# A change to a kernel

A Trainium2 kernel in raw Bass. Each change is traced through the code before it is run; then its result is given, and at the end why.

## The inputs

From the reference program:

~~~python
kernel_name = 'mk_sandwich_d1_jaxref_r8_119b2f'
~~~

The reference program's inputs, by name, type and shape:

~~~text
L0_attn_x_bld: float32 [4, 1024, 128]
L0_attn_Wq: float32 [128, 16, 64]
L0_attn_Wkv_down: float32 [128, 32]
L0_attn_Wk_up: float32 [32, 16, 64]
L0_attn_Wv_up: float32 [32, 16, 64]
L0_attn_Wout: float32 [16, 64, 128]
L0_ffn_ln1_g: float32 [128]
L0_ffn_ln1_b: float32 [128]
L0_ffn_Wqkv: float32 [128, 384]
L0_ffn_Wproj: float32 [128, 128]
L0_ffn_ln2_g: float32 [128]
L0_ffn_ln2_b: float32 [128]
L0_ffn_Wgate: float32 [128, 8]
L0_ffn_W1: float32 [8, 128, 512]
L0_ffn_b1: float32 [8, 512]
L0_ffn_W2: float32 [8, 512, 128]
L0_ffn_b2: float32 [8, 128]
~~~

## The kernel

This version passes the check below. Parts that the changes do not touch are left out, as marked.

~~~python
from contextlib import ExitStack
import concourse.bass as bass
from concourse import mybir
F32 = mybir.dt.float32
F32R = mybir.dt.float32r
BF16 = mybir.dt.bfloat16
U32 = mybir.dt.uint32
ALU = mybir.AluOpType
ACT = mybir.ActivationFunctionType
AX = mybir.AxisListType
P = 128
BANK = 512
BATCH, SEQ, DIM = 4, 1024, 128
TOK = BATCH * SEQ
BLOCKS = TOK // P
SB = SEQ // P
CHUNKS = SEQ // BANK
CB = BANK // P
HEADS, LATENT, KDIM = 16, 32, 64
GROUP = 4
GROUPS = HEADS // GROUP
# ... lines 22 to 24 left out
EXPERTS, HIDDEN, TOPK = 8, 512, 2
CAPACITY = 2 * TOK // EXPERTS
EPS = 1e-5
MASKED = -2.0 ** 126
STACK = 96
ROWS = STACK + 2
RING = 4
UNITS = 12 * GROUP
M_ITEMS = 24
M_PASS = 4 * (M_ITEMS + 2) + 2
class Tally:
    def __init__(self, sem, start=0, per=0):
        self.sem, self.start, self.per = sem, start, per
        self.base, self.n = start, 0
    def turn(self, i):
        self.base, self.n = self.start + i * self.per, 0
    def next(self, k=1):
        self.n += k
        return self.base + self.n
def key_blocks(c):
    return [(kb, max(0, kb - CB * c) * P) for kb in range(CB * (c + 1))]
def max_items():
# ... lines 47 to 88 stand in the diff
        self.scores_ready = sem(f"{name}_scores_ready")
# ... lines 90 to 97 stand in the diff
def build(nc, t, dump=None):
    with ExitStack() as ctx:
        tensors = {}
        def sb(name, shape, dt=F32, scope=ctx):
            tensors[name] = scope.enter_context(nc.sbuf_tensor(name, shape, dt))
            return tensors[name]
        def sem(name):
            return ctx.enter_context(nc.semaphore(name))
        tile_ps = ctx.enter_context(nc.psum_tensor("tile_ps", [P, 2, 2 * BANK], F32))
        score_ps = ctx.enter_context(nc.psum_tensor("score_ps", [P, 2, BANK], F32))
# ... lines 108 to 119 stand in the diff
        mean_var = sb("mean_var", [P, BLOCKS, 2])
        var_eps = sb("var_eps", [P, BLOCKS])
# ... lines 122 to 124 left out
        both = ctx.enter_context(ExitStack())
        q_stack = sb("q_stack", [P, RING, GROUP, SEQ], F32R, both)
# ... lines 127 to 133 stand in the diff
            xn_t = sb("xn_t", [P, TOK], F32, first)
            k_stack1 = sb("k_stack1", [P, RING, SEQ], F32R, first)
            v_blocks1 = sb("v_blocks1", [P, RING, SB, LATENT], F32, first)
# ... lines 137 to 140 left out
            attended = sb("attended", [P, GROUPS, SEQ], F32, first)
            down3 = sb("down3", [P, 3, LATENT], F32, first)
            absorbed_q = sb("absorbed_q", [P, HEADS * LATENT], F32, first)
            absorbed_o = sb("absorbed_o", [P, GROUPS, DIM], F32, first)
# ... lines 145 to 152 left out
        with ExitStack() as between:
# ... lines 154 to 159 left out
            qk_high = sb("qk_high", [P, 2, SEQ], F32R, between)
            qk_low = sb("qk_low", [P, 2, SEQ], F32R, between)
        k_stack2 = sb("k_stack2", [P, RING, GROUP, SEQ], F32R, second)
# ... lines 163 to 168 stand in the diff
        h2_t = sb("h2_t", [P, 2, SEQ], F32, last_part)
        ROUTE = [P, BLOCKS, EXPERTS]
# ... lines 171 to 204 left out
        w_loaded, consts, ones_rows = sem("w_loaded"), sem("consts"), sem("ones_rows")
# ... lines 206 to 209 left out
        a1 = Layer("a1", KDIM ** -0.5, True, LATENT, 3 * GROUP + 2, sem)
        a2 = Layer("a2", HD2 ** -0.5, False, HD2 + 1, 9, sem)
        a1.k_stack, a1.v_blocks = k_stack1, v_blocks1
# ... lines 213 to 225 stand in the diff
        h2_ready, logits_ready = sem("h2_ready"), sem("logits_ready")
        exp_in, exp_out, mask_ready, count_ready = sem("exp_in"), sem("exp_out"), sem("mask_ready"), sem("count_ready")
# ... lines 228 to 236 left out
        def passes(eng, do):
            with eng.Fori(0, BATCH - 1) as i:
                do(i, False)
            do(BATCH - 1, True)
# ... lines 241 to 263 stand in the diff
                for k in range(TOPK):
                    pool.indirect_dma_start(
# ... lines 266 to 276 left out
        def _(sp):
            for b in range(BATCH):
                sp.dma_start(x[:, blocks_of(b), :], tokens(t["x"], b)).then_inc(x_in[b], 16)
                if b == 0:
                    sp.dma_start(wq_raw, t["wq"].rearrange("d h k -> d (h k)")).then_inc(w_loaded, 16)
                    sp.dma_start(wk_raw, t["wk"].rearrange("c h k -> c (h k)")).then_inc(w_loaded, 16)
                    sp.dma_start(wv_raw, t["wv"].rearrange("c h k -> c (h k)")).then_inc(w_loaded, 16)
# ... lines 284 to 291 stand in the diff
                    sp.dma_start(q_stack[STACK + part:STACK + part + 1, r, :, :].bitcast(F32)
                                 .rearrange("p h (n q) -> p (h n) q", q=P),
                                 max_rows[n * part:n * (part + 1), :].bitcast(F32)).then_inc(a.max_in[r], 16)
            def slots_of(a, stack_in):
                tile_done = Tally(a.tile_done, 2, a.pass_tiles)
                for g in range(2):
                    if a.queries:
                        sp.wait_ge(a.tile_done, tile_done.next())
                    stack_in(g, 0)
                sp.wait_ge(a.tile_done, tile_done.next(M_ITEMS + 1))
                max_rows_in(a, 0)
# ... lines 303 to 320 stand in the diff
                for j in range(GROUP):
                    rows = slice(LATENT * j, LATENT * (j + 1))
                    for part, src in enumerate((q_high, q_high, q_low)):
                        sp.dma_start(q_stack[LATENT * part:LATENT * (part + 1), g, j, :].bitcast(F32),
                                     src[rows, :].bitcast(F32)).then_inc(done, 16)
# ... lines 326 to 328 left out
            def stack_in2(g, b):
                done = a2.stack_in[g]
                sp.wait_ge(qk_stored, 16 * 4 * BATCH)
                heads = slice(GROUP * g, GROUP * (g + 1))
# ... lines 333 to 345 left out
            for b in range(BATCH):
                sp.wait_ge(x1_ready, SB * (b + 1))
                sp.dma_start(tokens(x1_dram, b), x[:, blocks_of(b), :]).then_inc(x1_stored, 16)
                for w, dram in enumerate((q_dram, k_dram)):
                    sp.wait_ge(mid_dve, 2 * b + w + 1)
                    for low, src in enumerate((qk_high, qk_low)):
# ... lines 352 to 363 stand in the diff
                sp.dma_start(slots_in[CAPACITY * e:CAPACITY * (e + 1), :].rearrange("(p n) d -> p (n d)", p=P),
                             zeros[:]).then_inc(zeroed, 16)
# ... lines 366 to 395 left out
        def _(act):
# ... lines 397 to 402 left out
            def copy(out, src):
                return act.activation(out, src, ACT.Copy)
# ... lines 405 to 418 left out
            for j in range(GROUP):
                rows, col = slice(LATENT * j, LATENT * (j + 1)), BANK * (j % 2)
# ... lines 421 to 425 left out
            for b in range(BATCH):
                act.wait_ge(pre_ready, n + 1)
                copy(latent[0:STACK, SEQ * b:SEQ * (b + 1)], tile_ps[0:STACK, n % 2, :]).then_inc(high_written, 1)
                n += 1
            drain(latent_rows[:].rearrange("p n c -> p (n c)"), tile_ps[:, n % 2, :])
# ... lines 431 to 452 stand in the diff
                for _ in range(3):
                    square_root(b)
                act.wait_ge(mid_ready, 7 * b + 1)
                copy(h_t[:, b % 2, :], tile_ps[:, (7 * b) % 2, :]).then_inc(mid_act, 1)
# ... lines 457 to 482 left out
            for e in range(EXPERTS):
                act.wait_ge(w_in2[e % 2], 48 * (e // 2 + 1))
                for c in range(2):
                    for f in range(HIDDEN // P):
                        unit = 8 * e + 4 * c + f
# ... lines 488 to 491 left out
                                       bias=b1[:, e, f:f + 1]).then_inc(hid_done, 1)
            for b in range(BATCH):
# ... lines 494 to 501 stand in the diff
            for w, raw in enumerate((wk_raw, wv_raw)):
                for g in range(8):
                    at = (8 * w + g) * LATENT
# ... lines 505 to 507 left out
            for h in range(HEADS):
                k = slice(KDIM * (h % 2), KDIM * (h % 2 + 1))
                col = BANK * (h % 2) + LATENT * (h // 2)
# ... lines 511 to 528 left out
            for b in range(BATCH):
                pe.wait_ge(pre_done, n - 1)
                for c in range(CHUNKS):
                    at = SEQ * b + BANK * c
# ... lines 533 to 542 left out
            def attention(a):
                pe.sem_inc(a.quad_done, 2)
# ... lines 545 to 550 stand in the diff
                    pe.wait_ge(a.tile_done, tile_done.next())
                    tiles += 1
                    return tile_ps[:, (tiles - 1) % 2, :]
                def keys_of(r, h):
                    return a.k_stack[0:ROWS, r, :] if a.queries else a.k_stack[0:ROWS, r, h, :]
                def queries(g, b):
# ... lines 557 to 560 left out
                    last.then_inc(a.tile_ready, 1)
                def max_scores(r, heads, qb):
                    tile = next_tile()
                    keys = (qb + 1) * P
                    for at, h in enumerate(heads):
# ... lines 566 to 575 stand in the diff
                    tile = next_tile()
                    pe.transpose(tile[:, 0:P], max_parts[:].rearrange("p a b -> p (a b)").bitcast(F32),
                                 ident[:]).then_inc(a.tile_ready, 1)
                def score(r, c, kb, off, h, unit):
                    pe.wait_ge(a.probs_ready, probs_ready.next())
# ... lines 581 to 595 stand in the diff
                                         probs[:, (GROUP * quad + h) % 8, off:],
                                         start=kb == 0, stop=True, skip_group_check=True)
                    return last
                def sums(kb, off, quad):
                    for h in range(GROUP):
                        last = pe.matmul(sum_ps[LATENT * h:LATENT * (h + 1), off:], ones[:, 0:LATENT],
                                         probs[:, (GROUP * quad + h) % 8, off:],
                                         start=kb == 0, stop=True, skip_group_check=True)
                    return last
                def turn(drained):
                    pe.wait_ge(a.chunk_free, drained)
                    tile = next_tile()
# ... lines 608 to 613 stand in the diff
                pe.wait_ge(a.stack_in[0], 16 * a.q_dmas)
                for heads, qb in max_items():
                    max_scores(0, heads, qb)
# ... lines 617 to 657 stand in the diff
            pe.wait_ge(a1.tile_done, 2 + A1_TILES)
# ... lines 659 to 666 left out
            for b in range(BATCH):
# ... lines 668 to 682 left out
                for w in range(2):
                    tile = mid_tile(b, 5 + w)
                    for m in range(SB):
# ... lines 686 to 693 stand in the diff
                    pb, pk = divmod(3 * b + k - 2, 3)
# ... lines 695 to 763 left out
        def _(dve):
# ... lines 765 to 789 left out
            def norm_apply(out, src, b, signal=None):
                for n in range(SB * b, SB * (b + 1)):
                    ins = dve.tensor_scalar(out[:, n, :], src[:, n, :], mean_var[:, n, 0:1], rstd[:, n:n + 1],
                                            ALU.subtract, ALU.mult)
                    if signal is not None:
# ... lines 795 to 811 stand in the diff
                norm_apply(xn, x, b, normed)
            for b in range(BATCH):
                dve.wait_ge(high_written, b + 1)
                rows = slice(LATENT, 2 * LATENT)
                dve.tensor_tensor(latent[rows, SEQ * b:SEQ * (b + 1)], tile_ps[rows, (8 + b) % 2, :],
                                  latent[rows, SEQ * b:SEQ * (b + 1)].bitcast(F32), ALU.subtract).then_inc(pre_done, 1)
# ... lines 818 to 829 stand in the diff
                    nonlocal tiles
                    dve.wait_ge(a.tile_ready, tile_ready.next())
                    tile_done.next()
                    tiles += 1
                    return tile_ps[:, (tiles - 1) % 2, :]
                def queries(last_use):
# ... lines 836 to 838 left out
                    dve.tensor_copy(q_high[:], tile).then_inc(a.high_ready, 1)
                    dve.wait_ge(a.high_ready, high_ready.next())
                    dve.tensor_tensor(q_low[:], tile, q_high[:].bitcast(F32), ALU.subtract).then_inc(a.tile_done, 1)
# ... lines 842 to 875 stand in the diff
                    dve.reciprocal(turn_inv[:], tile[:, :, :, HD2:HD2 + 1]).then_inc(a.inverse_ready, 1)
                    dve.wait_ge(a.inverse_ready, inverse_ready.next())
                    out = x[:, bass.ds(i * SB + CB * c, CB), P // GROUP * g:P // GROUP * (g + 1)]
                    for m in range(CB):
# ... lines 880 to 885 stand in the diff
                for heads, qb in max_items():
                    max_scores(heads, qb)
                max_to_rows(None)
                tile_ready.start += a.first_tiles
# ... lines 890 to 913 stand in the diff
            dve.wait_ge(a1.tile_done, 2 + A1_TILES)
            dve.memset(v_tokens[:], 1.0).then_inc(v_ones, 1)
            for b in range(BATCH):
                norm_stats(xn, b)
                norm_apply(xn, xn, b)
                part = blocks_of(b)
                dve.tensor_tensor(x[:, part, :], x[:, part, :], xn[:, part, :], ALU.add).then_inc(x1_ready, SB)
                dve.wait_ge(x1_ready, SB * (b + 1))
                norm_stats(x, b)
                norm_apply(xn, x, b)
# ... lines 924 to 930 stand in the diff
                shape = [P, SB, 2 * HEADS, HD2 // 2]
                cos, sin = (rope[:, k, :, :].unsqueeze(2).broadcast_to(shape) for k in range(2))
# ... lines 933 to 942 left out
                if b:
                    dve.wait_ge(qk_stored, 16 * 4 * b)
                for w in range(2):
                    dve.wait_ge(qk_rounded, 2 * b + w + 1)
# ... lines 947 to 961 stand in the diff
            link(ins)
            for b in range(BATCH):
                part = blocks_of(b)
                dve.wait_ge(post_ready, 3 * b + 2)
                tile = tile_ps[:, (3 * b + 1) % 2, :].rearrange("p (n o) -> p n o", o=DIM)
                dve.tensor_tensor(xn[:, part, :], tile, xn[:, part, :], ALU.add).then_inc(post_dve, 1)
# ... lines 968 to 974 stand in the diff
            dve.wait_ge(logits_ready, 1)
            logits = value_ps[:, 0:BLOCKS * EXPERTS].rearrange("p (n e) -> p n e", e=EXPERTS)
            link(dve.tensor_reduce(row_value[:], logits, AX.X, ALU.max))
            dve.tensor_tensor(r0, logits, wide(row_value[:]), ALU.subtract).then_inc(exp_in, 1)
# ... lines 979 to 1069 left out
~~~

## The check

Each version is built for the chip and then run in the instruction-level simulator with its race detector on. The run must end, and the outputs must be finite and agree with the reference within bounds. A version can fail by a data race, a semaphore race, a deadlock, NaN or inf, wrong values, a read of memory that it has not written, or a refusal by the build. The simulator fills memory that was never written with NaN and refuses most reads of bytes that still belong to an earlier tile.

## Change 1, to the kernel above

~~~diff
--- before.py
+++ after.py
@@ -47,42 +47,58 @@
     short = [((h, h + 1), qb) for qb in range(CB) for h in (0, 2)]
     long = [((h,), qb) for qb in range(CB, SB) for h in range(GROUP)]
     return short + long
-def slot_steps(next_max, sums, turns):
+def pass_steps(layer, last):
     quads = [(c, kb, off) for c in range(CHUNKS) for kb, off in key_blocks(c)]
-    steps, items, done = [], max_items() if next_max else [], 0
-    places = 2 * (len(quads) - 1)
-    for n, quad in enumerate(quads):
-        for h in range(GROUP):
-            steps.append(("score", (quad, h), n))
-            if n and h == 0:
-                steps.append(("values", quads[n - 1], n - 1))
-                if not sums and quads[n - 1][0] != quad[0]:
-                    steps.append(("normalise", quads[n - 1][0], None))
-            if n and h == 2 and sums:
-                steps.append(("sums", quads[n - 1], n - 1))
-                if quads[n - 1][0] != quad[0]:
-                    steps.append(("normalise", quads[n - 1][0], None))
-            if n > 1 and h == 3 and turns and quads[n - 2][0] != quads[n - 1][0]:
-                steps.append(("turn", quads[n - 2][0], None))
-            if h % 2:
-                place = 2 * n + h // 2 + 1
-                want = min(len(items), -(-place * len(items) // places))
-                steps += [("max", item, None) for item in items[done:want]]
-                done = want
-                if next_max and place == places:
-                    steps.append(("max rows", None, None))
-    steps.append(("values", quads[-1], len(quads) - 1))
-    if sums:
-        steps.append(("sums", quads[-1], len(quads) - 1))
-    steps.append(("normalise", CHUNKS - 1, None))
-    if turns:
-        steps.append(("turn", CHUNKS - 1, None))
+    steps, after = [], []
+    def finish(g, c):
+        if layer.sums:
+            return [(g, "inverse", (c, m), None) for m in range(CB)] + [(g, "scale", c, None)]
+        return [(g, "turn", c, None)]
+    for g in range(GROUPS):
+        if layer.queries and not (last and g >= 2):
+            steps.append((g, "queries", None, None))
+        next_max = not (last and g == GROUPS - 1)
+        items, done = max_items() if next_max else [], 0
+        places = 2 * (len(quads) - 1)
+        for n, quad in enumerate(quads):
+            for h in range(GROUP):
+                steps.append((g, "score", (quad, h), n))
+                if h % 2:
+                    place = 2 * n + h // 2 + 1
+                    want = min(len(items), -(-place * len(items) // places))
+                    for item in items[done:want]:
+                        steps.append((g, "max", item, None))
+                        steps += [after.pop(0)] if after else []
+                    done = want
+                    if not next_max and after:
+                        steps.append(after.pop(0))
+                    if next_max and place == places:
+                        steps.append((g, "max rows", None, None))
+                if h == 1 and n:
+                    steps.append((g, "values", quads[n - 1], n - 1))
+                if h == 2 and n:
+                    if layer.sums:
+                        steps.append((g, "sums", quads[n - 1], n - 1))
+                    if quads[n - 1][0] != quad[0]:
+                        steps.append((g, "drain", quads[n - 1][0], None))
+                        after = after + finish(g, quads[n - 1][0])
+        steps.append((g, "values", quads[-1], len(quads) - 1))
+        if layer.sums:
+            steps.append((g, "sums", quads[-1], len(quads) - 1))
+        steps.append((g, "drain", CHUNKS - 1, None))
+        steps += after
+        after = finish(g, CHUNKS - 1)
+    steps += after
+    if layer.queries:
+        steps += [(g, "project", half, None) for half in range(2)]
     return steps
+TILED = ("queries", "max", "max rows", "turn", "project")
 class Layer:
     def __init__(self, name, scale, sums, v_width, q_dmas, sem):
         self.scale, self.sums, self.turns, self.v_width, self.q_dmas = scale, sums, not sums, v_width, q_dmas
         self.queries = sums
-        self.pass_tiles = 4 * (M_ITEMS + 1) + (4 + 2 if sums else 8)
+        self.pass_tiles = sum(kind in TILED for _, kind, _, _ in pass_steps(self, False))
+        self.last_tiles = sum(kind in TILED for _, kind, _, _ in pass_steps(self, True))
         self.first_tiles = M_ITEMS + 1 + (2 if sums else 0)
         self.tile_ready = sem(f"{name}_tile_ready")
         self.tile_done = sem(f"{name}_tile_done")
@@ -90,8 +106,11 @@
         self.probs_ready = sem(f"{name}_probs_ready")
         self.quad_done = sem(f"{name}_quad_done")
         self.inverse_ready = sem(f"{name}_inverse_ready")
+        self.inverted = sem(f"{name}_inverted")
         self.chunk_free = sem(f"{name}_chunk_free")
         self.high_ready = sem(f"{name}_high_ready")
+        self.masked = sem(f"{name}_masked")
+        self.mask_turn = sem(f"{name}_mask_turn")
         self.parts_ready = sem(f"{name}_parts_ready")
         self.stack_in = [sem(f"{name}_stack_in{r}") for r in range(RING)]
         self.max_in = [sem(f"{name}_max_in{r}") for r in range(RING)]
@@ -108,12 +127,10 @@
         value_ps = ctx.enter_context(nc.psum_tensor("value_ps", [P, BANK], F32))
         sum_ps = ctx.enter_context(nc.psum_tensor("sum_ps", [P, BANK], F32))
         ident = sb("ident", [P, P])
-        ident_bf = sb("ident_bf", [P, P], BF16)
-        late_key = sb("late_key", [P, P], BF16)
-        late_key_t = sb("late_key_t", [P, P], BF16)
+        late_key = sb("late_key", [P, SEQ], BF16)
         upper = sb("upper", [P, P])
         ones = sb("ones", [P, P])
-        affine = sb("affine", [P, 4, DIM])
+        affine1 = sb("affine1", [P, 2, DIM])
         x = sb("x", [P, BLOCKS, DIM])
         xn = sb("xn", [P, BLOCKS, DIM])
         stats = sb("stats", [P, BLOCKS, 6])
@@ -127,7 +144,7 @@
         probs = sb("probs", [P, 8, BANK], F32, both)
         sum_inv = sb("sum_inv", [P, BANK], F32, both)
         turn_inv = sb("turn_inv", [P, CB, GROUP, 1], F32, both)
-        max_neg = sb("max_neg", [P, GROUP, SB], F32, both)
+        max_of = sb("max_of", [P, GROUP, SB], F32, both)
         max_parts = sb("max_parts", [P, 4, GROUP * SB], F32R, both)
         max_rows = sb("max_rows", [P, P], F32R, both)
         with ExitStack() as first:
@@ -163,6 +180,7 @@
         second.close()
         both.close()
         last_part = ctx.enter_context(ExitStack())
+        affine2 = sb("affine2", [P, 2, DIM], F32, last_part)
         wproj = sb("wproj", [P, DIM], F32, last_part)
         wgate = sb("wgate", [P, EXPERTS], F32, last_part)
         turned = sb("turned", [P, 2, SEQ], F32, last_part)
@@ -213,13 +231,13 @@
         a2.k_stack, a2.v_blocks = k_stack2, v_blocks2
         PRE_TILES = 13
         QUADS = 12
-        A1_TILES = a1.first_tiles + (BATCH - 1) * a1.pass_tiles + a1.pass_tiles - 2 - (M_ITEMS + 1)
-        A2_TILES = a2.first_tiles + BATCH * a2.pass_tiles - (M_ITEMS + 1)
+        A1_TILES, A2_TILES = (a.first_tiles + (BATCH - 1) * a.pass_tiles + a.last_tiles for a in (a1, a2))
         x1_ready, x1_stored, h_ready = sem("x1_ready"), sem("x1_stored"), sem("h_ready")
         mid_loaded = sem("mid_loaded")
         mid_ready, mid_act, mid_dve = sem("mid_ready"), sem("mid_act"), sem("mid_dve")
         qk_drained, qk_turned, qk_rounded = sem("qk_drained"), sem("qk_turned"), sem("qk_rounded")
         qk_stored = sem("qk_stored")
+        cleared = sem("cleared")
         v_ones, stack_cleared = sem("v_ones"), sem("stack_cleared")
         late_loaded = sem("late_loaded")
         post_ready, post_act, post_dve = sem("post_ready"), sem("post_act"), sem("post_dve")
@@ -241,23 +259,45 @@
         @block.gpsimd
         def _(pool):
             pool.memset(ident[:], 0.0).then_inc(consts, 1)
-            pool.memset(ident_bf[:], 0.0).then_inc(consts, 1)
             pool.memset(late_key[:], 0.0).then_inc(consts, 1)
-            pool.memset(late_key_t[:], 0.0).then_inc(consts, 1)
             pool.memset(upper[:], 1.0).then_inc(consts, 1)
             pool.memset(ones[:], 1.0).then_inc(consts, 1)
-            pool.wait_ge(consts, 6)
-            for m in (ident, ident_bf):
-                pool.affine_select(out=m[:], in_=m[:], compare_op=ALU.not_equal, fill=1.0, base=0,
-                                   pattern=[[-1, P]], channel_multiplier=1).then_inc(consts, 1)
-            pool.affine_select(out=late_key[:], in_=late_key[:], compare_op=ALU.is_ge, fill=MASKED, base=0,
+            pool.wait_ge(consts, 4)
+            pool.affine_select(out=ident[:], in_=ident[:], compare_op=ALU.not_equal, fill=1.0, base=0,
                                pattern=[[-1, P]], channel_multiplier=1).then_inc(consts, 1)
-            pool.affine_select(out=late_key_t[:], in_=late_key_t[:], compare_op=ALU.is_ge, fill=MASKED,
-                               base=0, pattern=[[1, P]], channel_multiplier=-1).then_inc(consts, 1)
+            diagonal = late_key[:, SEQ - P:]
+            pool.affine_select(out=diagonal, in_=diagonal, compare_op=ALU.is_ge, fill=MASKED, base=0,
+                               pattern=[[-1, P]], channel_multiplier=1).then_inc(consts, 1)
             pool.affine_select(out=upper[:], in_=upper[:], compare_op=ALU.is_ge, fill=0.0,
                                base=0, pattern=[[1, P]], channel_multiplier=-1).then_inc(consts, 1)
-            pool.wait_ge(consts, 11)
+            pool.wait_ge(consts, 7)
             pool.memset(latent[STACK:P, :].bitcast(F32), 1.0).then_inc(ones_rows, 1)
+            def mask(a):
+                probs_ready = Tally(a.probs_ready, 2, UNITS * GROUPS)
+                turns = Tally(a.masked, 0, SB * GROUPS)
+                def slots(i, last):
+                    probs_ready.turn(i)
+                    for g, kind, what, quad in pass_steps(a, last):
+                        if kind != "score" or what[1] < GROUP - 1:
+                            continue
+                        (c, kb, off), _ = what
+                        exps = probs_ready.next(GROUP)
+                        if kb >= CB * c:
+                            pool.wait_ge(a.probs_ready, exps)
+                            pool.sem_inc(a.mask_turn, 1)
+                            part = probs[:, GROUP * (quad % 2):GROUP * (quad % 2 + 1), off:off + P]
+                            pool.affine_select(out=part, in_=part, compare_op=ALU.is_ge, fill=0.0, base=0,
+                                               pattern=[[0, GROUP], [1, P]], channel_multiplier=-1).then_inc(a.masked, 1)
+                passes(pool, slots)
+            mask(a1)
+            pool.wait_ge(a1.tile_done, 2 + A1_TILES)
+            for rows in (slice(LATENT, 2 * LATENT), slice(2 * LATENT, P)):
+                pool.memset(q_stack[rows].rearrange("p r h q -> p (r h q)").bitcast(F32), 0.0).then_inc(stack_cleared, 1)
+            pool.wait_ge(qk_stored, 16 * 4 * BATCH)
+            pool.wait_ge(stack_cleared, 2)
+            for r in (2, 3):
+                pool.memset(k_stack2[:, r].rearrange("p h q -> p (h q)").bitcast(F32), 1.0).then_inc(stack_cleared, 1)
+            mask(a2)
             pool.wait_ge(zeroed, 16 * EXPERTS)
             pool.wait_ge(routed, 1)
             for n in range(BLOCKS):
@@ -284,8 +324,8 @@
                     sp.dma_start(wout_raw, t["wout"].rearrange("(g two) k o -> (two k) g o", two=2)).then_inc(w_loaded, 16)
                     for r in range(3):
                         sp.dma_start(down3[:, r, :], t["wdown"]).then_inc(w_loaded, 16)
-            for k, name in enumerate(("ln1_g", "ln1_b", "ln2_g", "ln2_b")):
-                sp.dma_start(affine[:, k, :], t[name].partition_broadcast(P)).then_inc(w_loaded, 16)
+            for k, name in enumerate(("ln1_g", "ln1_b")):
+                sp.dma_start(affine1[:, k, :], t[name].partition_broadcast(P)).then_inc(w_loaded, 16)
             def max_rows_in(a, r):
                 for part in range(2):
                     n = GROUP * SB
@@ -303,18 +343,19 @@
                 tile_done.start += a.first_tiles
                 def slots(i, last):
                     tile_done.turn(i)
-                    for g in range(GROUPS):
-                        if not (last and g >= 2):
-                            if a.queries:
-                                sp.wait_ge(a.tile_done, tile_done.next())
-                            else:
-                                sp.wait_ge(a.inverse_ready, 2 * GROUPS * i + 2 * g + 1)
+                    at = -1
+                    for g, kind, what, _ in pass_steps(a, last):
+                        done = tile_done.next() if kind in TILED else None
+                        if kind == "queries":
+                            sp.wait_ge(a.tile_done, done)
                             stack_in((g + 2) % GROUPS, i if g < 2 else i + 1)
-                        if not (last and g == 3):
-                            sp.wait_ge(a.tile_done, tile_done.next(M_ITEMS + 1) + (1 if a.turns else 0))
+                        elif not a.queries and g > at and not (last and g >= 2):
+                            sp.wait_ge(a.inverse_ready, 2 * GROUPS * i + 2 * g + 1)
+                            stack_in((g + 2) % GROUPS, i if g < 2 else i + 1)
+                        if kind == "max rows":
+                            sp.wait_ge(a.tile_done, done)
                             max_rows_in(a, (g + 1) % RING)
-                        if a.turns:
-                            tile_done.next(2)
+                        at = max(at, g)
                 passes(sp, slots)
             def stack_in1(g, b):
                 done = a1.stack_in[g]
@@ -352,12 +393,14 @@
                         sp.dma_start(dram[b, low].rearrange("h c q -> (h c) q"),
                                      src[:, w, :].bitcast(F32)).then_inc(qk_stored, 16)
             sp.wait_ge(qk_stored, 16 * 4 * BATCH)
-            sp.wait_ge(stack_cleared, 4)
+            sp.wait_ge(stack_cleared, 6)
             sp.wait_ge(v_ones, 1)
             slots_of(a2, stack_in2)
             sp.wait_ge(a2.tile_done, 2 + A2_TILES)
             sp.dma_start(wproj[:], t["wproj"]).then_inc(late_loaded, 16)
             sp.dma_start(wgate[:], t["wgate"]).then_inc(late_loaded, 16)
+            for k, name in enumerate(("ln2_g", "ln2_b")):
+                sp.dma_start(affine2[:, k, :], t[name].partition_broadcast(P)).then_inc(late_loaded, 16)
             sp.dma_start(b1_rows[:], t["b1"].rearrange("e (f p) -> (e f) p", p=P)).then_inc(late_loaded, 16)
             sp.wait_ge(zeroed_src, 1)
             for e in range(EXPERTS):
@@ -431,22 +474,31 @@
             assert n == PRE_TILES
             def exponentials(a):
                 act.sem_inc(a.probs_ready, 2)
+                act.sem_inc(a.chunk_free, 1)
                 scores_ready = Tally(a.scores_ready, 0, UNITS * GROUPS)
-                quad_done = Tally(a.quad_done, 0, QUADS * GROUPS)
+                quad_used = Tally(a.quad_done, 0, QUADS * GROUPS)
+                quad_done = Tally(a.quad_done, 2, QUADS * GROUPS)
+                inverse_ready = Tally(a.inverse_ready, 2, 2 * GROUPS)
                 def slots(i, last):
-                    scores_ready.turn(i)
-                    quad_done.turn(i)
-                    for g in range(GROUPS):
-                        for kind, what, quad in slot_steps(False, a.sums, a.turns):
-                            if kind != "score":
-                                continue
+                    for tally in (scores_ready, quad_used, quad_done, inverse_ready):
+                        tally.turn(i)
+                    for g, kind, what, quad in pass_steps(a, last):
+                        if kind == "score":
                             (c, kb, off), h = what
                             u = GROUP * quad + h
                             if h == 0:
-                                act.wait_ge(a.quad_done, quad_done.next())
+                                act.wait_ge(a.quad_done, quad_used.next())
                             act.wait_ge(a.scores_ready, scores_ready.next())
                             act.activation(probs[:, u % 8, off:], score_ps[:, u % 2, off:], ACT.Exp,
                                            scale=a.scale).then_inc(a.probs_ready, 1)
+                        elif kind == "drain":
+                            act.wait_ge(a.quad_done, quad_done.next(len(key_blocks(what))))
+                            act.wait_ge(a.inverse_ready, inverse_ready.next())
+                            if a.sums:
+                                copy(attended[:, g, BANK * what:BANK * (what + 1)], value_ps[:])
+                                copy(sum_inv[:], sum_ps[:]).then_inc(a.chunk_free, 1)
+                            else:
+                                copy(sum_inv[:], value_ps[:]).then_inc(a.chunk_free, 1)
                 passes(act, slots)
             exponentials(a1)
             for b in range(BATCH):
@@ -494,8 +546,8 @@
                 square_root(b)
         @block.tensor
         def _(pe):
-            pe.wait_ge(consts, 11)
-            pe.wait_ge(w_loaded, 16 * 11)
+            pe.wait_ge(consts, 7)
+            pe.wait_ge(w_loaded, 16 * 9)
             for g in range(8):
                 last = pe.transpose(tile_ps[:, 0, P * g:P * (g + 1)], wq_raw[:, P * g:P * (g + 1)], ident[:])
             last.then_inc(pre_ready, 1)
@@ -545,6 +597,7 @@
                 tile_done = Tally(a.tile_done, 0, a.pass_tiles)
                 probs_ready = Tally(a.probs_ready, 0, UNITS * GROUPS)
                 chunk_free = Tally(a.chunk_free, 0, 2 * GROUPS)
+                masked = Tally(a.masked, 0, SB * GROUPS)
                 tiles = 0
                 def next_tile():
                     nonlocal tiles
@@ -566,10 +619,8 @@
                         for k0 in range(0, keys, BANK):
                             wide = max(2 * P, min(BANK, keys - k0))
                             col = BANK * at + k0
-                            pe.matmul(tile[:, col:col + wide], q_stack[0:STACK, r, h, P * qb:P * (qb + 1)],
-                                      keys_of(r, h)[0:STACK, k0:k0 + wide], start=True, stop=True, skip_group_check=True)
-                        last = pe.matmul(tile[:, BANK * at + keys - P:BANK * at + keys], ident_bf[:], late_key[:],
-                                         start=False, stop=True, skip_group_check=True)
+                            last = pe.matmul(tile[:, col:col + wide], q_stack[0:STACK, r, h, P * qb:P * (qb + 1)],
+                                             keys_of(r, h)[0:STACK, k0:k0 + wide], start=True, stop=True)
                     last.then_inc(a.tile_ready, 1)
                 def max_to_rows(parts):
                     pe.wait_ge(a.parts_ready, parts)
@@ -581,15 +632,15 @@
                     start = min(off, BANK - 2 * P)
                     last = pe.matmul(score_ps[:, unit % 2, start:], keys_of(r, h)[:, P * kb:P * (kb + 1)],
                                      q_stack[0:ROWS, r, h, BANK * c + start:BANK * (c + 1)],
-                                     start=True, stop=True, skip_group_check=True)
-                    if kb >= CB * c:
-                        last = pe.matmul(score_ps[:, unit % 2, off:off + P], ident_bf[:], late_key_t[:],
-                                         start=False, stop=True, skip_group_check=True)
+                                     start=True, stop=True)
                     last.then_inc(a.scores_ready, 1)
                 def values(r, c, kb, off, quad, ready):
                     if kb == 0:
                         pe.wait_ge(a.chunk_free, chunk_free.next())
-                    pe.wait_ge(a.probs_ready, ready)
+                    if kb >= CB * c:
+                        pe.wait_ge(a.masked, masked.next())
+                    else:
+                        pe.wait_ge(a.probs_ready, ready)
                     for h in range(GROUP):
                         v = a.v_blocks[:, r, kb, :] if a.queries else a.v_blocks[:, r, kb, h, :]
                         last = pe.matmul(value_ps[LATENT * h:LATENT * h + a.v_width, off:], v,
@@ -608,6 +659,15 @@
                     for m in range(CB):
                         last = pe.transpose(tile[:, P * m:P * (m + 1)], sum_inv[:, P * m:P * (m + 1)], ident[:])
                     last.then_inc(a.tile_ready, 1)
+                def project(half, scaled):
+                    pe.wait_ge(a.inverse_ready, 2 * scaled + 3)
+                    tile = next_tile()
+                    for m in range(CB):
+                        q = P * (CB * half + m)
+                        for g in range(GROUPS):
+                            mm = pe.matmul(tile[:, P * m:P * (m + 1)], attended[:, g, q:q + P],
+                                           absorbed_o[:, g, :], start=g == 0, stop=g == GROUPS - 1)
+                    mm.then_inc(a.tile_ready, 1)
                 if a.queries:
                     queries(0, 0)
                     queries(1, 0)
@@ -617,41 +677,34 @@
                 max_to_rows(1)
                 tile_done.start += a.first_tiles
                 def slots(i, last):
-                    for tally in (tile_done, probs_ready, chunk_free):
+                    for tally in (tile_done, probs_ready, chunk_free, masked):
                         tally.turn(i)
-                    for g in range(GROUPS):
-                        nxt = (g + 1) % RING
-                        if a.queries and not (last and g >= 2):
+                    at = -1
+                    for g, kind, what, quad in pass_steps(a, last):
+                        if kind == "queries":
                             queries((g + 2) % GROUPS, i if g < 2 else i + 1)
-                        if not (last and g == 3):
-                            pe.wait_ge(a.stack_in[nxt], 16 * a.q_dmas * (i + (1 if g < 3 else 2)))
-                        pe.wait_ge(a.max_in[g], 32 * (i + 1))
-                        exps = UNITS * (GROUPS * i + g) + 2
-                        for kind, what, quad in slot_steps(not (last and g == 3), a.sums, a.turns):
-                            if kind == "score":
-                                score(g, *what[0], what[1], GROUP * quad + what[1])
-                            elif kind == "max":
-                                max_scores(nxt, *what)
-                            elif kind == "max rows":
-                                max_to_rows(GROUPS * i + g + 2)
-                            elif kind == "values":
-                                mm = values(g, *what, quad, exps + GROUP * (quad + 1))
-                                if not a.sums:
-                                    mm.then_inc(a.quad_done, 1)
-                            elif kind == "sums":
-                                sums(*what[1:], quad).then_inc(a.quad_done, 1)
-                            elif kind == "turn":
-                                turn(2 * (GROUPS * i + g) + what + 2)
-                    if a.queries:
-                        pe.wait_ge(a.chunk_free, 2 * GROUPS * (i + 1) + 1)
-                        for half in range(2):
-                            tile = next_tile()
-                            for m in range(CB):
-                                q = P * (CB * half + m)
-                                for g in range(GROUPS):
-                                    mm = pe.matmul(tile[:, P * m:P * (m + 1)], attended[:, g, q:q + P],
-                                                   absorbed_o[:, g, :], start=g == 0, stop=g == GROUPS - 1)
-                            mm.then_inc(a.tile_ready, 1)
+                            continue
+                        if g > at:
+                            if not (last and g == 3):
+                                pe.wait_ge(a.stack_in[(g + 1) % RING], 16 * a.q_dmas * (i + (1 if g < 3 else 2)))
+                            pe.wait_ge(a.max_in[g], 32 * (i + 1))
+                            at = g
+                        if kind == "score":
+                            score(g, *what[0], what[1], GROUP * quad + what[1])
+                        elif kind == "max":
+                            max_scores((g + 1) % RING, *what)
+                        elif kind == "max rows":
+                            max_to_rows(GROUPS * i + g + 2)
+                        elif kind == "values":
+                            mm = values(g, *what, quad, UNITS * (GROUPS * i + g) + 2 + GROUP * (quad + 1))
+                            if not a.sums:
+                                mm.then_inc(a.quad_done, 1)
+                        elif kind == "sums":
+                            sums(*what[1:], quad).then_inc(a.quad_done, 1)
+                        elif kind == "turn":
+                            turn(2 * (GROUPS * i + g) + what + 2)
+                        elif kind == "project":
+                            project(what, GROUPS * i + GROUPS)
                 passes(pe, slots)
             attention(a1)
             pe.wait_ge(mid_loaded, 48)
@@ -686,8 +739,9 @@
                         last = pe.transpose(tile[:, P * m:P * (m + 1)], qk[:, m, DIM * w:DIM * (w + 1)], ident[:])
                     last.then_inc(mid_ready, 1)
             pe.wait_ge(mid_dve, 2 * BATCH)
+            pe.wait_ge(cleared, 1)
             attention(a2)
-            pe.wait_ge(late_loaded, 48)
+            pe.wait_ge(late_loaded, 80)
             pe.wait_ge(a2.tile_done, 2 + A2_TILES)
             def post_tile(b, k):
                 if 3 * b + k >= 2:
@@ -795,17 +849,18 @@
                         ins.then_inc(signal, 1)
                 if signal is None:
                     link(ins)
-            def gain_and_bias(buf, b, k, signal):
+            def gain_and_bias(buf, b, vectors, signal):
                 part = buf[:, blocks_of(b), :]
-                for op, which in ((ALU.mult, k), (ALU.add, k + 1)):
-                    vector = affine[:, which, :].unsqueeze(1).broadcast_to([P, SB, DIM])
+                for which, op in enumerate((ALU.mult, ALU.add)):
+                    vector = vectors[:, which, :].unsqueeze(1).broadcast_to([P, SB, DIM])
                     ins = dve.tensor_tensor(part, part, vector, op)
                     if op == ALU.mult:
                         link(ins)
                     else:
                         ins.then_inc(signal, 1)
             link(dve.memset(max_parts[:].rearrange("p a b -> p (a b)").bitcast(F32), 0.0))
-            dve.wait_ge(w_loaded, 16 * 11)
+            dve.wait_ge(w_loaded, 16 * 9)
+            dve.wait_ge(consts, 7)
             for b in range(BATCH):
                 dve.wait_ge(x_in[b], 16)
                 norm_stats(x, b)
@@ -818,12 +873,10 @@
             def attention(a):
                 dve.sem_inc(a.tile_done, 2)
                 dve.sem_inc(a.inverse_ready, 3)
-                dve.sem_inc(a.chunk_free, 1)
                 tile_ready = Tally(a.tile_ready, 0, a.pass_tiles)
                 tile_done = Tally(a.tile_done, 2, a.pass_tiles)
                 high_ready = Tally(a.high_ready, 0, (2 if a.queries else 1) * GROUPS)
-                quad_done = Tally(a.quad_done, 2, QUADS * GROUPS)
-                inverse_ready = Tally(a.inverse_ready, 3, 2 * GROUPS)
+                inverted = Tally(a.inverted, 0, 2 * GROUPS)
                 chunk_free = Tally(a.chunk_free, 1, 2 * GROUPS)
                 tiles = 0
                 def next_tile():
@@ -842,34 +895,33 @@
                 def max_scores(heads, qb):
                     tile = next_tile()
                     keys = (qb + 1) * P
-                    if len(heads) == 2:
-                        src = tile.rearrange("p (h k) -> p h k", h=2)[:, :, 0:keys]
-                    else:
-                        src = tile[:, 0:keys]
-                    dve.tensor_reduce(max_neg[:, heads[0]:heads[-1] + 1, qb], src, AX.X, ALU.max,
-                                      negate=True).then_inc(a.tile_done, 1)
+                    for at, h in enumerate(heads):
+                        row = tile[:, BANK * at:BANK * at + keys]
+                        ins = dve.tensor_tensor_reduce(row, row, late_key[:, SEQ - keys:], 1.0, MASKED, ALU.add, ALU.max,
+                                                       max_of[:, h, qb:qb + 1])
+                    ins.then_inc(a.tile_done, 1)
                 def max_to_rows(last_use):
                     dve.wait_ge(a.tile_done, tile_done.base + tile_done.n)
-                    flat = max_neg[:].rearrange("p h n -> p (h n)")
-                    dve.tensor_copy(max_parts[:, 0, :], flat).then_inc(a.high_ready, 1)
+                    flat = max_of[:].rearrange("p h n -> p (h n)")
+                    dve.tensor_scalar(max_parts[:, 0, :], flat, -1.0, None, ALU.mult).then_inc(a.high_ready, 1)
                     dve.wait_ge(a.high_ready, high_ready.next())
-                    dve.tensor_tensor(max_parts[:, 1, :], flat, max_parts[:, 0, :].bitcast(F32),
-                                      ALU.subtract).then_inc(a.parts_ready, 1)
+                    dve.scalar_tensor_tensor(out=max_parts[:, 1, :], in0=flat, scalar=-1.0, in1=max_parts[:, 0, :].bitcast(F32),
+                                             op0=ALU.mult, op1=ALU.subtract).then_inc(a.parts_ready, 1)
                     tile = next_tile()
                     if last_use:
                         dve.wait_ge(*last_use)
                     dve.tensor_copy(max_rows[:], tile[:, 0:P]).then_inc(a.tile_done, 1)
-                def normalise(g, c):
-                    dve.wait_ge(a.quad_done, quad_done.next(len(key_blocks(c))))
-                    if a.sums:
-                        dve.wait_ge(a.chunk_free, chunk_free.base + chunk_free.n)
-                        dve.reciprocal(sum_inv[:], sum_ps[:]).then_inc(a.inverse_ready, 1)
-                        dve.wait_ge(a.inverse_ready, inverse_ready.next())
-                        dve.tensor_tensor(attended[:, g, BANK * c:BANK * (c + 1)], value_ps[:], sum_inv[:],
-                                          ALU.mult).then_inc(a.chunk_free, 1)
-                    else:
-                        dve.tensor_copy(sum_inv[:], value_ps[:]).then_inc(a.chunk_free, 1)
-                    chunk_free.next()
+                def inverse(c, m):
+                    part = sum_inv[:, P * m:P * (m + 1)]
+                    if m == 0:
+                        dve.wait_ge(a.chunk_free, chunk_free.next())
+                    ins = dve.reciprocal(part, part)
+                    if m == CB - 1:
+                        ins.then_inc(a.inverted, 1)
+                def scale(g, c):
+                    dve.wait_ge(a.inverted, inverted.next())
+                    part = attended[:, g, BANK * c:BANK * (c + 1)]
+                    dve.tensor_tensor(part, part, sum_inv[:], ALU.mult).then_inc(a.inverse_ready, 1)
                 def turn(g, c, i):
                     tile = next_tile()[:, 0:BANK].rearrange("p (m h v) -> p m h v", m=CB, h=GROUP)
                     dve.wait_ge(a.tile_done, tile_done.base + tile_done.n - 1)
@@ -880,6 +932,7 @@
                         ins = dve.tensor_tensor(out[:, m, :].rearrange("p (h v) -> p h v", h=GROUP), tile[:, m, :, 0:HD2],
                                                 turn_inv[:, m, :, :].broadcast_to([P, GROUP, HD2]), ALU.mult)
                     ins.then_inc(a.tile_done, 1)
+                inverse_ready = Tally(a.inverse_ready, 3, 2 * GROUPS)
                 if a.queries:
                     queries(None)
                     queries((a.stack_in[0], 16 * a.q_dmas))
@@ -890,24 +943,24 @@
                 tile_done.start += a.first_tiles
                 high_ready.start += 3 if a.queries else 1
                 def slots(i, last):
-                    for tally in (tile_ready, tile_done, high_ready, quad_done, inverse_ready, chunk_free):
+                    for tally in (tile_ready, tile_done, high_ready, inverse_ready, inverted, chunk_free):
                         tally.turn(i)
-                    for g in range(GROUPS):
-                        if a.queries and not (last and g >= 2):
+                    for g, kind, what, quad in pass_steps(a, last):
+                        if kind == "queries":
                             queries((a.stack_in[(g + 1) % RING], 16 * a.q_dmas * (i + (1 if g < 3 else 2))))
-                        for kind, what, quad in slot_steps(not (last and g == 3), a.sums, a.turns):
-                            if kind == "max":
-                                max_scores(*what)
-                            elif kind == "max rows":
-                                max_to_rows((a.max_in[g], 32 * (i + 1)))
-                            elif kind == "normalise":
-                                normalise(g, what)
-                            elif kind == "turn":
-                                turn(g, what, i)
-                    if a.queries:
-                        for half in range(2):
+                        elif kind == "max":
+                            max_scores(*what)
+                        elif kind == "max rows":
+                            max_to_rows((a.max_in[g], 32 * (i + 1)))
+                        elif kind == "inverse":
+                            inverse(*what)
+                        elif kind == "scale":
+                            scale(g, what)
+                        elif kind == "turn":
+                            turn(g, what, i)
+                        elif kind == "project":
                             tile = next_tile()
-                            dve.tensor_copy(xn[:, bass.ds(i * SB + CB * half, CB), :],
+                            dve.tensor_copy(xn[:, bass.ds(i * SB + CB * what, CB), :],
                                             tile[:, 0:BANK].rearrange("p (n o) -> p n o", o=DIM)).then_inc(a.tile_done, 1)
                 passes(dve, slots)
             attention(a1)
@@ -924,7 +977,7 @@
                 norm_stats(xn, b)
                 dve.wait_ge(x1_stored, 16 * (b + 1))
                 norm_apply(x, xn, b)
-                gain_and_bias(x, b, 0, h_ready)
+                gain_and_bias(x, b, affine1, h_ready)
                 dve.wait_ge(mid_loaded, 48)
                 dve.wait_ge(qk_drained, 4 * (b + 1))
                 halves = [v[:].rearrange("p n (s two j) -> p n s two j", two=2, j=HD2 // 2) for v in (qk_raw, qk)]
@@ -947,15 +1000,15 @@
                     dve.tensor_tensor(qk_low[:, w, :], tile_ps[:, (7 * b + 5 + w) % 2, :],
                                       qk_high[:, w, :].bitcast(F32), ALU.subtract).then_inc(mid_dve, 1)
             dve.wait_ge(qk_stored, 16 * 4 * BATCH)
-            for rows in range(LATENT, STACK, LATENT):
-                dve.memset(q_stack[rows:rows + LATENT].rearrange("p r h q -> p (r h q)").bitcast(U32), 0).then_inc(stack_cleared, 1)
-                dve.memset(k_stack2[rows:rows + LATENT].rearrange("p r h q -> p (r h q)").bitcast(U32), 0).then_inc(stack_cleared, 1)
-            dve.memset(k_stack2[STACK:P].rearrange("p r h q -> p (r h q)").bitcast(F32), 1.0).then_inc(stack_cleared, 1)
-            dve.memset(value_ps[:], 0.0).then_inc(stack_cleared, 1)
-            dve.wait_ge(stack_cleared, 6)
+            dve.wait_ge(stack_cleared, 2)
+            for r in (0, 1):
+                dve.memset(k_stack2[:, r].rearrange("p h q -> p (h q)").bitcast(F32), 1.0).then_inc(stack_cleared, 1)
+            dve.memset(value_ps[:], 0.0).then_inc(cleared, 1)
+            dve.wait_ge(cleared, 1)
             attention(a2)
             dve.wait_ge(a2.tile_done, 2 + A2_TILES)
             dve.memset(zeros[:], 0.0).then_inc(zeroed_src, 1)
+            dve.wait_ge(late_loaded, 80)
             for e in range(EXPERTS):
                 dve.memset(rank[:, :, e], float(EXPERTS - e))
                 ins = dve.memset(first_slot[:, :, e], float(CAPACITY * e - 1))
@@ -968,7 +1021,7 @@
                 dve.wait_ge(post_dve, b + 1)
                 norm_stats(xn, b)
                 norm_apply(x, xn, b)
-                gain_and_bias(x, b, 2, h2_ready)
+                gain_and_bias(x, b, affine2, h2_ready)
             r0, r1, r2 = (r[:] for r in route)
             def wide(v):
                 return v.unsqueeze(2).broadcast_to([P, BLOCKS, EXPERTS])
~~~

### Trace

1. Hunks in order.
- `pass_steps` replaces `slot_steps`; it yields (g, kind, what, quad) for a whole pass. `TILED`, `pass_tiles` and `last_tiles` are counted from it.
- `Layer` gains `inverted`, `masked` and `mask_turn`.
- SBUF: `ident_bf` and `late_key_t` go, `late_key` becomes [P, SEQ] BF16, `affine` is split into `affine1` and `affine2` (`last_part`), `max_neg` becomes `max_of`.
- GpSimd: fewer consts, `mask(a)` on `probs`, memsets of `q_stack` and half of `k_stack2`.
- SP: 9 weight DMAs, step-driven ring loads, `stack_cleared` 6, two more `late_loaded` DMAs.
- ACT: drains `value_ps`/`sum_ps` and owns `chunk_free`.
- PE: mask matmuls go; `masked`, `project` and `cleared` are used.
- DVE: `tensor_tensor_reduce` for the max, `inverse`, `scale`, waits on `consts`, `late_loaded` and `cleared`.

2. Tile counts. a1: 4 queries + 4*(24+1) + 2 project = 106; last pass 2 + 75 + 2 = 79, and the old total also gives 106-2-25 = 79. a2: 100 + 8 turns = 108, last 83. `first_tiles` is 27 and 25. The buffer index `(tiles - 1) % 2` is fixed when the loop body is traced, so the pass count must be even: 106 and 108 are. PE, DVE and SP count the same list, so tile numbers agree.

3. Drain counts. `key_blocks` gives 4 and 8 quads, 12 in all. ACT waits `quad_done` at 2+4 = 6, then 14; PE adds 2 and then one per quad, so 6 means quads 0 to 3 are finished. Exps use `quad_used` from 0: quad 2 waits 3, that is quad 0 done, which frees its half of `probs`. At i=3 the base is 3*48 in both tallies.

4. `chunk_free`. ACT adds 1, then 1 per drain. PE's first `values` with kb 0 waits 1, the second 2 (drain 0), the third 3. Sums of quad 0 of a chunk follow its values on PE, so they also follow the drain. DVE `inverse` m=0 waits 2 for the first drain. Two ACT copies carry one increment, on the second; the Trainium skill (the PSUM page) gives ScalarE a strict FIFO queue, so the first copy, into `attended`, is ahead of the signalled one.

5. Reuse of `sum_inv`. ACT waits `inverse_ready` 3, 4, 5...; DVE starts it at 3 and a1 adds one per `scale`, so drain 1 needs scale 0. Scale waits `inverted`, raised by the last of four reciprocals. In a2 the increment is the reciprocal of a turned tile, which follows PE's transposes of `sum_inv`. Project waits `2 * scaled + 3` = 8(i+1)+3, all eight scales. The next pass's drain into `attended` waits for a quad that PE finishes after `project`. No overwrite.

6. Is there a cycle? Drain 0 stands at quad 4, h=2, after sums of quad 3; its inverse steps come after a max item at h=3 or later. ACT's drain 1 needs scale 0, which may still be in `after` and be emitted after that drain. DVE's scale 0 needs only drain 0 and DVE's own earlier steps, none of them drain 1. With `g == 3` of the last pass there are no max items, and `after` is popped at each odd h instead. All other waits point to earlier steps in the common list. Closed.

7. Steps of g-1 inside slot g. `at` only grows, so the leftover turn or scale does not repeat waits. SP in a2 waits `2*GROUPS*i+2*g+1`: with 3 initial counts, for slot s this is 2s-2 turns, so slot s-2 is finished before its ring place is rewritten. `max rows` falls at place 22, n=10, h=3, after all 24 items.

8. Mask. `late_key[:, SEQ - keys:]` puts its triangle over the last 128 keys: entries with f > p hold -2^126, exact in BF16. DVE waits `consts` 7 (4 memsets + 3 selects). The reduce takes one PSUM input and one SBUF input, and writes F32 into PSUM: legal by the PSUM page, which allows one PSUM tensor input and 4-byte writes. For two heads, each row lies in its own bank, columns 0 to at most 511. The row spans two banks only on one head, whose tile DVE owns until `tile_done`. `max_of` is complete over h and qb; the minus sign is put back by the -1.0 operands, and the second part is -max minus the rounded part.

9. GpSimd select on `probs`: keeps q - p >= 0 over [4, 128] at `off`; SBUF only. It waits 2+4(n+1) exps, and PE waits `masked.next()` for kb >= 4c: 4 + 4 = 8 = SB per slot, per pass 32 on both sides. Values precede sums on PE, so sums read masked data as well. Exps above the diagonal are now taken without the mask; could they overflow? They need a future score about 88 scaled units above the row's max. The inputs are not printed; normalised tokens make this unlikely.

10. Clearing before a2. Pool zeroes `q_stack` rows 32 to 127 after all a1 tiles, then waits `qk_stored` before filling `k_stack2` r=2,3. DVE waits `stack_cleared` 2 before adding its own, so count 2 can only come from Pool; total 2+2+2 = 6, SP's wait. Ones in `k_stack2` rows 32 to 95 meet zero rows of `q_stack`; rows 96 and 97 need ones for the two max rows. Is `between` free when Pool writes? The store of `qk_low` follows DVE's subtract, which follows PE's transposes of `qk`, and PE order covers its `h_t` reads. The rows that `stack_in2` fills below 32 are left out. `value_ps` zeros reach PE through `cleared`, and ACT through `quad_done`.

11. Counts for DMAs. w_loaded: 3 + 1 + 3 + 2 = 9, matching `16 * 9`. late_loaded: 2 + 2 + 1 = 5, matching 80 on PE and DVE. SP issues these before `zeroed_src`, so DVE's new wait cannot block it. `affine2` is loaded after the last a2 tile, when DVE, ACT, Pool and PE have left the reused bytes. Other waits on these semaphores, if any, are in left-out lines.

12. Space: common buffers change by -256-256+1792-1024 = +256 bytes per partition, and `last_part` by another 1024. The total cannot be formed from the printed lines.

13. Weighing. No fault was found. The riskiest access is ACT's overwrite of `sum_inv` and `attended` beside DVE and PE, closed by `act.wait_ge(a.inverse_ready, inverse_ready.next())` and the quad wait. What remains is the 256 bytes, the form of `tensor_tensor_reduce`, and the unmasked exponentials. The forecast is a pass.

Verdict before the run: it passes the check (chance of passing: 77 in 100).

### Result

The version passed the check.

## Why change 1 passed

A near version failed with a data race:

~~~text
RaceCondition: Single-core race (core 0)
WRITE(q_stack) without proper synchronization with prior op WRITE(q_stack) that updates a2_stack_in3 to 16, but this WRITE only waited on a2_stack_in3 >= 0. Both are SDMA packets (numbered per (queue, engine) ring, over the whole run, in the order their producers registered them): prior is packets on HWDGE queue of SP (qSPDynamicHW) engines 0,1,2,3,4,5,6,7 (#323 on engine 0); current is packets on HWDGE queue of SP (qSPDynamicHW) engines 0,1,2,3,4,5,6,7 (#332 on engine 0): same ring (engine 0), but no packet from #323 up to (not including) #332 carries DMB or WB, and a bit on the later packet  [cut]
[cut]
~~~

From that version to this one:

~~~diff
--- before.py
+++ after.py
@@ -71,4 +71,6 @@
                         steps += [after.pop(0)] if after else []
                     done = want
+                    if not next_max and after:
+                        steps.append(after.pop(0))
                     if next_max and place == places:
                         steps.append((g, "max rows", None, None))
@@ -354,5 +356,5 @@
                             sp.wait_ge(a.tile_done, done)
                             max_rows_in(a, (g + 1) % RING)
-                        at = g
+                        at = max(at, g)
                 passes(sp, slots)
             def stack_in1(g, b):
~~~

The delicate place is SP's walk over `pass_steps`. `steps += [after.pop(0)] if after else []` leaves a turn of slot g-1 among slot g's steps, so g falls back once. SP loads a ring place when `elif not a.queries and g > at and not (last and g >= 2):` holds. `at = max(at, g)` lets that hold once per slot.

The near version had `at = g`. In a2's first pass, the late turn of slot 0 inside slot 1 returns `at` to 0, so the next step of slot 1 calls `stack_in((g + 2) % GROUPS, ...)` again, for place 3. The message agrees: two SP writes to `q_stack`, the prior one raising `a2_stack_in3` to 16, the later waiting only on >= 0. Packets #323 and #332 are 9 apart, likely the first DMA of two loads, since a2's `q_dmas` is 9. The rule, from the message and the DMA page: being on one ring does not by itself order a DMA's read or write after an earlier DMA's write; the page's cure is a wait on the completion semaphore. a1 is untouched, since its loads hang on `kind == "queries"`.

Elsewhere the counts hold: `inverse_ready` holds back ACT's drains, `masked` gates values, and the tile totals match.

The trace in hindsight. Step 7 decided it: "`at` only grows, so the leftover turn or scale does not repeat waits" is the point where the near version broke, though step 13 ranked ACT's overwrite as riskier.

Step 3, "At i=3 the base is 3*48 in both tallies": `quad_done` starts at 2, so its base is 146; `quad_used` has 144.

Step 6, "may still be in `after` and be emitted after that drain": the at most five entries queued at drain 0 are popped by place 13, or by place 14 in the last slot, before the final drain.

Step 4 closes `attended` on queue order, which is not a completion claim; the race detector accepted it. Step 10 rests partly on the left-out `stack_in2`. The result settles space, `tensor_tensor_reduce` and unmasked exponentials for these inputs; the chip was not run.

To carry over. When a schedule lets steps of an earlier slot run inside a later one, check that any "new slot" test in each engine's walk cannot fire twice, since a repeated DMA load has no wait on the first write's completion between its two writes.
